# A change to a kernel

A Trainium2 kernel in Tile for eight cores. Each change is traced through the code before it is run; then its result is given, and at the end why.

## The inputs

From the reference program:

~~~python
kernel_name = 'mk_adj_resnorm_d1_adj_512_f7b6cd'
_drawn_inputs = setup_float32
def setup_float32(seed: int = 0):
    np.random.seed(seed)
    _w = jnp.asarray
    def _rec_inputs():
        import jax
        import jax.numpy as jnp
        _gk = jax.random.key(0)
        x = 7.34e-05 + 1 * jax.random.normal(jax.random.fold_in(_gk, 1), (16, 1024, 512), jnp.float32)
        _a = jax.random.bernoulli(jax.random.fold_in(_gk, 2), 0.03125, (1024, 1024))
        _a = jnp.logical_or(_a, jnp.swapaxes(_a, -1, -2))
        _a = jnp.logical_or(_a, jnp.eye(1024, dtype=bool))
        _af = _a.astype(jnp.float32)
        adj = _af
        return x, adj
    x, adj = _rec_inputs()
    def _L0_gnn_setup():
        import jax, jax.numpy as jnp
        import numpy as np
        B, N, D, H = (16, 1025, 512, 8)
        LN_EPS = 1e-05
        def _make_mask(key, n):
            n_proto = n - 1
            adj = jax.random.bernoulli(key, 0.03, (n_proto, n_proto)).astype(jnp.float32)
            adj = jnp.clip(adj + adj.T + jnp.eye(n_proto, dtype=jnp.float32), 0.0, 1.0)
            mask = jnp.zeros((n, n), dtype=jnp.float32)
            mask = mask.at[0, :].set(1.0).at[:, 0].set(1.0)
            mask = mask.at[1:, 1:].set(adj)
            return mask
        key = jax.random.key(0)
        ks = jax.random.split(key, 7)
        s = 1.0 / np.sqrt(D)
        return {'x': jax.random.normal(ks[0], (B, N, D), dtype=jnp.float32), 'w_qkv': jax.random.uniform(ks[1], (D, 3 * D), dtype=jnp.float32, minval=-s, maxval=s), 'w_proj': jax.random.uniform(ks[2], (D, D), dtype=jnp.float32, minval=-s, maxval=s), 'b_proj': jnp.zeros((D,), dtype=jnp.float32), 'ln_gamma': jnp.ones((D,), dtype=jnp.float32), 'ln_beta': jnp.zeros((D,), dtype=jnp.float32), 'attn_mask': _make_mask(ks[3], N)}
    _L0_gnn_all = _L0_gnn_setup()
    _L0_gnn_in = {k: v for k, v in _L0_gnn_all.items() if k in ('w_qkv', 'w_proj', 'b_proj', 'ln_gamma', 'ln_beta', )}
    del _L0_gnn_all
    return {
        "x": x,
        "adj": adj,
        "L0_gnn_w_qkv": _L0_gnn_in["w_qkv"],
        "L0_gnn_w_proj": _L0_gnn_in["w_proj"],
        "L0_gnn_b_proj": _L0_gnn_in["b_proj"],
        "L0_gnn_ln_gamma": _L0_gnn_in["ln_gamma"],
        "L0_gnn_ln_beta": _L0_gnn_in["ln_beta"],
    }
def setup_float32(seed=0):
    import zlib
    import numpy as np
    out = dict(_drawn_inputs(seed))
    spreads = {'L0_gnn_b_proj': (0.0, 0.1), 'L0_gnn_ln_gamma': (1.0, 0.2), 'L0_gnn_ln_beta': (0.0, 0.1)}
    factors = {}
    for name, (base, spread) in spreads.items():
        noise = np.random.default_rng([zlib.crc32(name.encode()), seed]).standard_normal(out[name].shape)
        drawn = base * np.exp(spread * noise) if base else spread * noise
        out[name] = jnp.asarray(drawn.astype(out[name].dtype))
    for name, factor in factors.items():
        out[name] = (out[name] * factor).astype(out[name].dtype)
    return out
def setup_inputs():
    return {k: jnp.asarray(v).astype(jnp.bfloat16) for k, v in setup_float32(0).items()}
~~~

## The kernel

This version passes the check below. Parts that the changes do not touch are left out, as marked.

~~~python
import concourse.bass as bass
import concourse.tile as tile
from concourse import mybir
from concourse.libnrt import ArmIdentity
from concourse.kernels.custom_comms.mesh import tile_mesh_allgather_device
from concourse.kernels.custom_comms.operand import get_peer_info
BF = mybir.dt.bfloat16
F32 = mybir.dt.float32
ALU = mybir.AluOpType
ACTF = mybir.ActivationFunctionType
D = 512
N = 1024
H = 8
HD = 64
NT = 8
KT = 4
EPS = 1e-5
# ... lines 18 to 21 left out
def kernel(tc, ins, outs):
    nc = tc.nc
    x, adj = ins["x"], ins["adj"]
    wqkv, wproj = ins["L0_gnn_w_qkv"], ins["L0_gnn_w_proj"]
    bproj, gam, bet = ins["L0_gnn_b_proj"], ins["L0_gnn_ln_gamma"], ins["L0_gnn_ln_beta"]
    out = outs[0]
    import contextlib
# ... lines 29 to 41 stand in the diff
        wp = const.tile([128, KT, D], BF, name="wp")
        adjb = const.tile([128, N], BF, name="adjb")
        adjbT = const.tile([128, NT * 128], BF, name="adjbT")
        adjT = const.tile([128, 8, NT * 128], BF, name="adjT")
        ident = const.tile([128, 128], BF, name="ident")
        gb = const.tile([128, D], BF, name="gb")
        bb = const.tile([128, D], BF, name="bb")
        be = const.tile([128, D], BF, name="be")
        xr = x[:, :, :].rearrange("b (t p) d -> b p t d", p=128)
        wr = wqkv[:, :].rearrange("(k p) c -> p k c", p=128)
        warm = const.tile([128, 512], BF, name="warm")
        nc.vector.memset(warm[:], 0.0)
        nc.sync.dma_start(out=xs[:, 0, 0:2, :], in_=xr[0, :, 0:2, :])
        nc.scalar.dma_start(out=wq[:, :, 0:2 * D], in_=wr[:, :, 0:2 * D])
        nc.sync.dma_start(out=xs[:, 0, 2:4, :], in_=xr[0, :, 2:4, :])
        nc.sync.dma_start(out=xs[:, 0, 4:8, :], in_=xr[0, :, 4:8, :])
        nc.sync.dma_start(out=adjb[:], in_=adj[:, :])
        nc.sync.dma_start(out=wq[:, :, 2 * D:], in_=wr[:, :, 2 * D:])
        def late_loads():
            nc.scalar.dma_start(out=xs[:, 1, 0:4, :], in_=xr[1, :, 0:4, :])
            nc.scalar.dma_start(out=xs[:, 1, 4:8, :], in_=xr[1, :, 4:8, :])
            nc.scalar.dma_start(out=wp[:], in_=wproj[:, :].rearrange("(k p) c -> p k c", p=128))
            nc.scalar.dma_start(out=gb[:], in_=gam[:].partition_broadcast(128))
            nc.scalar.dma_start(out=bb[:], in_=bproj[:].partition_broadcast(128))
            nc.scalar.dma_start(out=be[:], in_=bet[:].partition_broadcast(128))
        nc.gpsimd.memset(ident[:], 0.0)
        nc.gpsimd.affine_select(
            out=ident[:], in_=ident[:], pattern=[[-1, 128]], compare_op=ALU.not_equal,
            fill=1.0, base=0, channel_multiplier=1,
        )
        xT = [None, None]
        QT = [[None] * 4, [None] * 4]
        KTt = [[None] * 4, [None] * 4]
        V = [const.tile([128, NT, H, HD + 1], BF, name=f"V{b}") for b in range(2)]
        for b in range(2):
# ... lines 77 to 84 stand in the diff
                nc.vector.tensor_reduce(out=s[:, k:k + 1], in_=wp[:, k, :], axis=mybir.AxisListType.X, op=ALU.add)
            nc.vector.tensor_reduce(out=s[:, KT:KT + 1], in_=bb[:], axis=mybir.AxisListType.X, op=ALU.add)
            m = small.tile([128, KT + 1], F32, name="cmean")
            nc.vector.tensor_scalar(out=m[:], in0=s[:], scalar1=-1.0 / D, scalar2=None, op0=ALU.mult)
            for k in range(KT):
                nc.vector.tensor_scalar(out=wpc[:, k, :], in0=wp[:, k, :], scalar1=m[:, k:k + 1], scalar2=None, op0=ALU.add)
            nc.vector.tensor_scalar(out=bbc[:], in0=bb[:], scalar1=m[:, KT:KT + 1], scalar2=None, op0=ALU.add)
        def xpose_x(b, t):
            if t == 0:
                xT[b] = const.tile([128, KT, N], BF, name="xT", tag="xT", bufs=2)
            ps = ps_m.tile([128, KT, 128], BF, name="pxT", tag="m")
            for k in range(KT):
                nc.tensor.transpose(ps[:, k, :], xs[:, b, t, k * 128:(k + 1) * 128], ident[:])
            nc.vector.tensor_copy(xT[b][:, :, t * 128:(t + 1) * 128], ps[:])
        def xpose_adj():
            ps = ps_m.tile([128, NT, 128], BF, name="paT", tag="m")
            for jt in range(NT):
# ... lines 102 to 109 left out
        onesr = const.tile([1, 128], BF, name="onesr")
        nc.gpsimd.memset(quart[:], 0.25)
        nc.gpsimd.memset(onesr[:], 1.0)
        GS = {}
        def x_norm_v(b, t):
            sq = work.tile([128, D], BF, name="sqx", tag="sq")
            nc.vector.scalar_tensor_tensor(out=sq[:], in0=xs[:, b, t, :], scalar=1.0, in1=xs[:, b, t, :],
                                           op0=ALU.mult, op1=ALU.mult, accum_out=ss[:, b, t:t + 1])
        def x_norm(b, t):
            sq = work.tile([128, D], BF, name="sqx", tag="sq")
            nc.scalar.activation(sq[:], xs[:, b, t, :], ACTF.Square, accum_out=ss[:, b, t:t + 1])
        def gram():
            G = ps_s.tile([128, 2, 512], F32, name="pG", tag="S")
            Gv = G[0:64].rearrange("p a (h e) -> p a h e", e=64)
            for w in range(2):
                for h in range(H):
                    c0 = w * D + h * 64
# ... lines 127 to 150 stand in the diff
            r1 = small.tile([64, 1], BF, name="gr1", bufs=1)
            nc.vector.tensor_reduce(out=r1[:], in_=r[:], axis=mybir.AxisListType.X, op=ALU.max)
            GS["r"] = r1
        def gram4():
            l4 = ps_m.tile([1, 64], F32, name="pl4", tag="m")
            nc.tensor.matmul(l4[:], GS["r"][:], ident[0:64, 0:64], start=True, stop=True)
            l1 = small.tile([1, 1], F32, name="gl1", bufs=1)
            nc.vector.tensor_reduce(out=l1[:], in_=l4[:], axis=mybir.AxisListType.X, op=ALU.max)
            nc.gpsimd.tensor_tensor(out=lam[:], in0=l1[:], in1=quart[:], op=ALU.pow)
        def shift1(b):
            m = small.tile([128, 1], BF, name="xm", bufs=1)
            nc.vector.tensor_reduce(out=m[:], in_=ss[:, b, :], axis=mybir.AxisListType.X, op=ALU.max)
            px = ps_m.tile([1, 128], F32, name="pxm", tag="m")
            nc.tensor.matmul(px[:], m[:], ident[:], start=True, stop=True)
            x2 = small.tile([1, 1], F32, name="x2", bufs=1)
            nc.vector.tensor_reduce(out=x2[:], in_=px[:], axis=mybir.AxisListType.X, op=ALU.max)
            GS["x", b] = small.tile([1, 1], BF, name="xl", bufs=1)
            nc.vector.tensor_tensor(out=GS["x", b][:], in0=x2[:], in1=lam[:], op=ALU.mult)
# ... lines 169 to 176 left out
        def proj_qk(b, hp, which, half, damped=True):
            ps = ps_m.tile([128, 512], F32, name="pqk", tag="m")
            c0 = which * D + hp * 128
            for k in range(KT):
                nc.tensor.matmul(ps[:], wq[:, k, c0:c0 + 128], xT[b][:, k, half * 512:(half + 1) * 512],
                                 start=(k == 0), stop=(k == KT - 1))
            L = (QT if which == 0 else KTt)[b]
            if L[hp] is None:
                L[hp] = const.tile([128, N], BF, name=f"QK{which}_{hp}", tag=f"QK{which}_{hp}")
            dst = L[hp]
            if which == 0 and damped:
                nc.scalar.mul(dst[:, half * 512:(half + 1) * 512], ps[:], damp[:, b:b + 1])
            else:
                nc.scalar.copy(dst[:, half * 512:(half + 1) * 512], ps[:])
        def proj_v(b, t):
            ps = ps_m.tile([128, 512], F32, name="pv", tag="m")
            for k in range(KT):
                nc.tensor.matmul(ps[:], xT[b][:, k, t * 128:(t + 1) * 128], wq[:, k, 2 * D:3 * D],
                                 start=(k == 0), stop=(k == KT - 1))
            nc.vector.tensor_copy(V[b][:, t, :, 0:HD], ps[:].rearrange("p (h d) -> p h d", h=H))
        units = [(ch, hp) for ch in range(len(CHUNKS)) for hp in range(4)]
        LASTU = len(units) - 1
        steps = []
        for u, (ch, hp) in enumerate(units):
# ... lines 201 to 203 left out
        PT = {}
        AV = {}
        OS = {}
        OUTC = {}
        def geom(u):
            ch, hp = units[u]
            b, t0, n = CHUNKS[ch]
            return ch, b, hp, t0, n, 128 * n
        def s_group(u, g):
            ch, b, hp, t0, n, w = geom(u)
            if g == 0:
                PT[u] = ptp.tile([128, NT, 2, w], BF, name="PT", tag="PT")
            pt = PT[u]
            per = 512 // w
            pss = []
            for i in range(2):
                j0 = (2 * g + i) * per
                ps = ps_s.tile([128, 2, 512], F32, name="pS", tag="S")
                pv = ps[:].rearrange("p h (a q) -> p h a q", q=w)
                for a in range(per):
                    jt = j0 + a
                    for hh in range(2):
                        nc.tensor.matmul(
                            pv[:, hh, a, :], KTt[b][hp][hh * 64:(hh + 1) * 64, jt * 128:(jt + 1) * 128],
                            QT[b][hp][hh * 64:(hh + 1) * 64, t0 * 128:t0 * 128 + w], start=True, stop=True)
                pss.append((j0, pv))
            for j0, pv in pss:
                if per == 1:
                    nc.scalar.activation(pt[:, j0], pv[:, :, 0, :], ACTF.Exp, scale=0.125)
                else:
                    nc.scalar.activation(pt[:, j0:j0 + per].rearrange("p a h q -> p h a q"), pv, ACTF.Exp, scale=0.125)
        def mask_group(u, g):
# ... lines 236 to 243 stand in the diff
                    pv = PT[u][:, jt].rearrange("p h (r i) -> p h r i", i=128)
                    eng.tensor_tensor(out=pv, in0=pv, in1=mk, op=ALU.mult)
        def av_group(u, g):
# ... lines 247 to 260 stand in the diff
                    OS[ch] = work.tile([128, n, D], BF, name="Osb", tag="Osb", bufs=2)
                o = OS[ch]
                r = small.tile([128, 2, n], F32, name="rz")
                nc.vector.reciprocal(r[:], AV[u][:, :, :, HD])
# ... lines 265 to 387 stand in the diff
        def check_rows():
            m = small.tile([1, 1], F32, name="bmax", bufs=1)
            nc.vector.tensor_reduce(out=m[:], in_=bound[0:1, :], axis=mybir.AxisListType.X, op=ALU.max)
            nc.vector.tensor_scalar(out=okmine[:], in0=m[:].broadcast_to([1, 8]), scalar1=1.0, scalar2=None, op0=ALU.mult)
        def decide():
            m = small.tile([1, 1], F32, name="mall", bufs=1)
            nc.vector.tensor_reduce(out=m[:], in_=okgath[:], axis=mybir.AxisListType.XY, op=ALU.max)
            nc.vector.tensor_scalar(out=badi[:], in0=m[:], scalar1=SAFE, scalar2=None, op0=ALU.is_gt)
        mineb = nc.dram_tensor("slow_mine", [2, N, D], BF, kind="Internal")
        everyb = nc.dram_tensor("slow_every", [8, 2, N, D], BF, kind="Internal")
        def slow_path():
            sm = ptp.tile([128, N], F32, name="sm", tag="PT")
            bias = ptp.tile([128, N], F32, name="bias", tag="PT")
            sc = ptp.tile([128, 3, N], BF, name="sc", tag="PT")
            p, msk = sc[:, 0], sc[:, 1]
            pT = sc[:, 2].rearrange("p (a b) -> p a b", a=NT)
            o = work.tile([128, D], BF, name="Oslow", tag="Osb", bufs=2)
            ot = work.tile([128, D], BF, name="outslow", tag="outc", bufs=2)
            for b in range(2):
# ... lines 407 to 414 left out
                with tc.For_i(0, NT, 1) as r0_:
                    i0 = r0_ * 128
# ... lines 417 to 423 left out
                    qrow = work.tile([128, 4, 128], BF, name="qrow", tag="qrow", bufs=1)
                    for hp in range(4):
                        nc.vector.tensor_copy(qrow[:, hp, :], QT[b][hp][:, bass.ds(i0, 128)])
                    for h in range(H):
                        hp, r0 = h // 2, (h % 2) * 64
                        pS = ps_s.tile([128, 2, 512], F32, name="pSs", tag="S")
                        for half in range(2):
                            nc.tensor.matmul(pS[:, half, :], qrow[r0:r0 + 64, hp, :],
                                             KTt[b][hp][r0:r0 + 64, half * 512:(half + 1) * 512], start=True, stop=True)
                        nc.vector.tensor_tensor(out=sm[:], in0=pS[:].rearrange("p a b -> p (a b)"), in1=bias[:], op=ALU.add)
                        mx = small.tile([128, 1], F32, name="mx")
                        nc.vector.tensor_reduce(out=mx[:], in_=sm[:], axis=mybir.AxisListType.X, op=ALU.max)
                        nb = small.tile([128, 1], F32, name="nb")
                        nc.vector.tensor_scalar(out=nb[:], in0=mx[:], scalar1=-0.125, scalar2=None, op0=ALU.mult)
                        nc.scalar.activation(p, sm[:], ACTF.Exp, scale=0.125, bias=nb[:])
                        nc.vector.tensor_tensor(out=p, in0=p, in1=msk, op=ALU.mult)
                        pp = ps_m.tile([128, NT, 128], BF, name="pp", tag="m")
# ... lines 441 to 447 stand in the diff
                        rr = small.tile([128, 1], F32, name="rr")
                        nc.vector.reciprocal(rr[:], pa[:, HD:HD + 1])
                        nc.vector.tensor_scalar(out=o[:, h * 64:(h + 1) * 64], in0=pa[:, 0:HD], scalar1=rr[:],
# ... lines 451 to 457 stand in the diff
        outr = out[:, :, :].rearrange("(r b) (t p) d -> b t r p d", r=8, p=128)
        outp = out[:, :, :].rearrange("(r b) (t p) d -> b r p t d", r=8, p=128)
        NP_ = len(PIECES)
        with tc.collective(replica_groups=[list(range(8))], shared_outs=[r[:] for r in recv] + [okgath[:], adjT[:]], sems=NP_ + 2) as cc:
            def send(q):
                ch, i0, n = PIECES[q]
                b, t0, _ = CHUNKS[ch]
                t0 += i0
                for arm in tc.SwitchCoreId([mybir.EngineType.Pool, mybir.EngineType.SP], n=128):
                    rank = arm.logical % 8
                    chip = [ArmIdentity(k, n=128) for k in range(int(arm) // 8 * 8, int(arm) // 8 * 8 + 8)]
                    pas = {a.logical % 8: a.pa for a in chip}
                    src = OUTC[ch][:, i0:i0 + n, :]
                    if rank == 0:
                        inc = sum(bin(get_peer_info(pas[r], arm.pa).peer_dma_mask).count("1") for r in range(1, 8))
                        nc.sync.dma_start(out=outp[b, 0][:, t0:t0 + n, :], in_=src)
                        cc.wait_inc(cc.sems[q], inc, acquire=[recv[q][:]])
                        if n > 1:
                            for r in range(1, 8):
                                nc.sync.dma_start(out=outp[b, r][:, t0:t0 + n, :], in_=recv[q][r])
                        else:
                            nc.sync.dma_start(out=outr[b, t0, 1:8], in_=recv[q][1:8, :, 0, :])
                    else:
                        pi = get_peer_info(arm.pa, pas[0])
                        cc.remote_dma(recv[q][rank], src, remote_sem=cc.sems[q], pid=pi.peer_pid,
                                      routing_id=pi.peer_routing_id, dma_engine_mask=pi.peer_dma_mask)
# ... lines 484 to 486 left out
            def add(dl, cost, f, *a, est=0):
                heapq.heappush(bg, (dl, cnt[0], cost, f, a, est))
                cnt[0] += 1
            def pop(s):
                for i, t in enumerate(sorted(bg)):
                    if t[5] <= s:
                        bg.remove(t)
                        heapq.heapify(bg)
                        t[3](*t[4])
                        return t[2]
                return None
# ... lines 498 to 504 stand in the diff
                xpose_x(0, 1)
                x_norm(0, 0)
                x_norm(0, 1)
                gram()
# ... lines 509 to 543 stand in the diff
                timed = {}
                def at(s, cost, f, *a):
                    timed.setdefault(s, []).append((cost, f, a))
                def gather_flag():
                    check_rows()
# ... lines 549 to 555 stand in the diff
                    add(18 + 2 * t, 1.05, proj_v, 1, t, est=10)
                at(18, 0.1, shift1, 1)
                at(19, 0.1, shift2, 1)
                at(22, 0.0, gather_flag)
                at(56, 0.0, decide)
                at(12, 0.0, center_proj)
# ... lines 562 to 564 left out
                for s in range(nstep + LAG):
                    lag = LAG if s < 48 else (3 if s < 61 else 2)
                    n = 0
                    while w_ <= s - lag and w_ < nstep and n < 2:
                        av_at.setdefault(s, []).append(w_)
# ... lines 570 to 572 left out
                for s in range(nstep + 2):
# ... lines 574 to 576 left out
                        s_group(*steps[s][:2])
                    if 0 < s <= nstep:
                        mask_group(*steps[s - 1][:2])
                    for w_ in av_at.get(s, []):
                        u, g, n = steps[w_]
                        av_group(u, g)
# ... lines 583 to 607 stand in the diff
                    credit = min(credit + 1.0, 1.0)
                    while bg and credit > 0:
                        r_ = pop(s)
                        if r_ is None:
# ... lines 612 to 619 stand in the diff
            slow_path()
~~~

## The check

Each version is built for the chip and then run in the instruction-level simulator with its race detector on. The run must end, and the outputs must be finite and agree with the reference within bounds. A version can fail by a data race, a semaphore race, a deadlock, NaN or inf, wrong values, a read of memory that it has not written, or a refusal by the build. The simulator fills memory that was never written with NaN and refuses most reads of bytes that still belong to an earlier tile. Tile gives a tile its slot at its first write; tiles of one tag take their slots in the order in which the code first writes them, while other ready work may be reordered; a deadlock over slots is found when the kernel is built.

## Change 1, to the kernel above

~~~diff
--- before.py
+++ after.py
@@ -29,13 +29,13 @@
     with contextlib.ExitStack() as st:
         const = st.enter_context(tc.tile_pool(name="const", bufs=1))
         ptp = st.enter_context(tc.tile_pool(name="ptp", bufs=3))
-        work = st.enter_context(tc.tile_pool(name="work", bufs=3))
+        work = st.enter_context(tc.tile_pool(name="work", bufs=2))
         small = st.enter_context(tc.tile_pool(name="small", bufs=8))
         ps_s = st.enter_context(tc.tile_pool(name="ps_s", bufs=2, space=bass.MemoryType.PSUM))
         ps_av = st.enter_context(tc.tile_pool(name="ps_av", bufs=1, space=bass.MemoryType.PSUM))
         ps_m = st.enter_context(tc.tile_pool(name="ps_m", bufs=2, space=bass.MemoryType.PSUM))
-        CHUNKS = [(0, 0, 4), (0, 4, 4), (1, 0, 4), (1, 4, 2), (1, 6, 2)]
-        PIECES = [(0, 0, 4), (1, 0, 4), (2, 0, 4), (3, 0, 2), (4, 0, 1), (4, 1, 1)]
+        CHUNKS = [(0, 0, 4), (0, 4, 4), (1, 0, 4), (1, 4, 2), (1, 6, 1), (1, 7, 1)]
+        PIECES = [(0, 0, 4), (1, 0, 4), (2, 0, 4), (3, 0, 2), (4, 0, 1), (5, 0, 1)]
         recv = [nc.dram_tensor(f"recv{q}", [8, 128, n, D], BF, kind="Internal") for q, (_, _, n) in enumerate(PIECES)]
         xs = const.tile([128, 2, NT, D], BF, name="xs")
         wq = const.tile([128, KT, 3 * D], BF, name="wq")
@@ -77,8 +77,7 @@
             nc.gpsimd.memset(V[b][:, :, :, HD:HD + 1], 1.0)
         mhalf = const.tile([128, 1], F32, name="mhalf")
         nc.gpsimd.memset(mhalf[:], -0.5)
-        wpc = const.tile([128, KT, D], BF, name="wpc")
-        bbc = const.tile([128, D], BF, name="bbc")
+        wpc, bbc = wp, bb
         def center_proj():
             s = small.tile([128, KT + 1], F32, name="csum")
             for k in range(KT):
@@ -127,24 +126,24 @@
                     for k in range(KT):
                         nc.tensor.matmul(Gv[:, w, h, :], wq[:, k, c0:c0 + 64], wq[:, k, c0:c0 + 64],
                                          start=(k == 0), stop=(k == KT - 1))
-            GS["g"] = const.tile([64, 2, H, 64], BF, name="Gs")
-            nc.vector.tensor_copy(GS["g"][:, 0], Gv[:, 0])
-            nc.scalar.copy(GS["g"][:, 1], Gv[:, 1])
+            GS["g"] = [const.tile([64, H, 64], BF, name=f"Gs{w}") for w in range(2)]
+            nc.vector.tensor_copy(GS["g"][0][:], Gv[:, 0])
+            nc.scalar.copy(GS["g"][1][:], Gv[:, 1])
         def gram2():
             g = GS["g"]
             A = ps_s.tile([128, 2, 512], F32, name="pA", tag="S")
             Av = A[0:64].rearrange("p a (h e) -> p a h e", e=64)
             for w in range(2):
                 for h in range(H):
-                    nc.tensor.matmul(Av[:, w, h, :], g[:, w, h, :], g[:, 1 - w, h, :], start=True, stop=True)
-            GS["a"] = const.tile([64, 2, H, 64], BF, name="As")
-            nc.vector.tensor_copy(GS["a"][:, 0], Av[:, 0])
-            nc.scalar.copy(GS["a"][:, 1], Av[:, 1])
+                    nc.tensor.matmul(Av[:, w, h, :], g[w][:, h, :], g[1 - w][:, h, :], start=True, stop=True)
+            GS["a"] = [const.tile([64, H, 64], BF, name=f"As{w}") for w in range(2)]
+            nc.vector.tensor_copy(GS["a"][0][:], Av[:, 0])
+            nc.scalar.copy(GS["a"][1][:], Av[:, 1])
         def gram3():
             a_ = GS["a"]
             A2 = ps_m.tile([128, H, 64], F32, name="pA2", tag="m")
             for h in range(H):
-                nc.tensor.matmul(A2[0:64, h, :], a_[:, 1, h, :], a_[:, 0, h, :], start=True, stop=True)
+                nc.tensor.matmul(A2[0:64, h, :], a_[1][:, h, :], a_[0][:, h, :], start=True, stop=True)
             r = small.tile([64, H], F32, name="gr", bufs=1)
             nc.vector.tensor_reduce(out=r[:], in_=A2[0:64], axis=mybir.AxisListType.X, op=ALU.add,
                                     apply_absolute_value=True)
@@ -236,8 +235,14 @@
             ch, b, hp, t0, n, w = geom(u)
             per = 512 // w
             for i in range(2):
-                on_pool = i == 1 and u < LASTU - 1 and (g < 3 if n == 4 else g == 0)
+                on_pool = i == 1 and (g < 3 if n == 4 else g == 0 and n == 2)
                 eng = nc.gpsimd if on_pool else nc.vector
+                if n == 1:
+                    j0 = i * per
+                    mk = adjT[:, t0, j0 * 128:(j0 + per) * 128].rearrange("p (a i) -> p a i", i=128)
+                    pv = PT[u][:, j0:j0 + per]
+                    eng.tensor_tensor(out=pv, in0=pv, in1=mk.unsqueeze(2).broadcast_to([128, per, 2, 128]), op=ALU.mult)
+                    continue
                 for a in range(per):
                     jt = (2 * g + i) * per + a
                     mk = adjT[:, t0:t0 + n, jt * 128:(jt + 1) * 128].unsqueeze(1).broadcast_to([128, 2, n, 128])
@@ -247,14 +252,17 @@
             ch, b, hp, t0, n, w = geom(u)
             per = 512 // w
             if g == 0:
-                pav = ps_av.tile([128, 2, 512], F32, name="pAV", tag="av")
+                if n == 4:
+                    pav = ps_av.tile([128, 2, 512], F32, name="pAV", tag="av", offset=0)
+                else:
+                    pav = ps_av.tile([128, 2, 256], F32, name="pAV", tag=f"av{u % 2}", offset=2048 * (u % 2))
                 AV[u] = pav[:, :, 0:n * (HD + 1)].rearrange("p h (i d) -> p h i d", d=HD + 1)
             for jt in range(2 * g * per, 2 * (g + 1) * per):
                 for hh in range(2):
                     for it in range(n):
                         nc.tensor.matmul(
                             AV[u][:, hh, it, :], PT[u][:, jt, hh, it * 128:(it + 1) * 128],
-                            V[b][:, jt, hp * 2 + hh, :], start=(jt == 0 and it == 0), stop=(jt == NT - 1),
+                            V[b][:, jt, hp * 2 + hh, :], start=(jt == 0 and it == 0 and (n == 4 or hh == 0)), stop=(jt == NT - 1),
                             skip_group_check=True)
             if g == n - 1:
                 if hp == 0:
@@ -265,123 +273,124 @@
                 ov = o[:, :, hp * 128:(hp + 1) * 128].rearrange("p i (h d) -> p h i d", h=2)
                 nc.vector.tensor_tensor(out=ov, in0=AV[u][:, :, :, 0:HD],
                                         in1=r[:].unsqueeze(3).broadcast_to([128, 2, n, HD]), op=ALU.mult)
-        def rsqrt(o, v):
-            ve = small.tile([128, 1], F32, name="ve")
+        onef = const.tile([128, 1], F32, name="onef")
+        nc.gpsimd.memset(onef[:], 1.0)
+        def rsqrt(o, v, n):
+            ve = small.tile([128, n], F32, name="ve")
             nc.vector.tensor_scalar(out=ve[:], in0=v, scalar1=EPS, scalar2=None, op0=ALU.add)
-            nc.gpsimd.tensor_tensor(out=o[:], in0=ve[:], in1=mhalf[:], op=ALU.pow)
-        def finish_T(o_t):
-            pT = ps_m.tile([128, KT, 128], BF, name="pOT", tag="m")
-            for k in range(KT):
-                nc.tensor.transpose(pT[:, k, :], o_t[:, k * 128:(k + 1) * 128], ident[:])
-            oT = work.tile([128, KT, 128], BF, name="oT", tag="oT")
-            nc.vector.tensor_copy(oT[:], pT[:])
-            return oT
-        def finish(oT, x_t):
-            ps = ps_m.tile([128, D], F32, name="pO", tag="m")
-            for k in range(KT):
-                nc.tensor.matmul(ps[:], oT[:, k, :], wpc[:, k, :], start=(k == 0), stop=(k == KT - 1))
-            oc = work.tile([128, D], BF, name="oc", tag="oc", bufs=4)
-            nc.vector.tensor_tensor(out=oc[:], in0=ps[:], in1=bbc[:], op=ALU.add)
-            sq = work.tile([128, D], BF, name="sq", tag="sq")
-            var = small.tile([128, 1], F32, name="var")
-            nc.scalar.activation(sq[:], oc[:], ACTF.Square, scale=float(D) ** -0.5, accum_out=var[:])
-            xb = work.tile([128, D], BF, name="xb", tag="xb", bufs=4)
-            nc.gpsimd.tensor_tensor(out=xb[:], in0=x_t, in1=be[:], op=ALU.add)
-            return dict(oc=oc, var=var, xb=xb)
-        def ln1(L):
-            L["rstd"] = small.tile([128, 1], F32, name="rstd")
-            rsqrt(L["rstd"], L["var"][:])
-        def ln2(L):
-            oc, xb = L["oc"], L["xb"]
-            w = work.tile([128, D], BF, name="w", tag="w")
-            nc.vector.tensor_scalar(out=w[:], in0=gb[:], scalar1=L["rstd"][:], scalar2=1.0, op0=ALU.mult, op1=ALU.add)
+            nc.gpsimd.tensor_tensor(out=o, in0=ve[:], in1=mhalf[:].broadcast_to([128, n]), op=ALU.pow)
+        LN = {}
+        def ln_T(key, tiles, evac):
+            n = len(tiles)
+            pT = ps_m.tile([128, n, KT, 128], BF, name="pOT", tag="m")
+            for i, o_t in enumerate(tiles):
+                for k in range(KT):
+                    nc.tensor.transpose(pT[:, i, k, :], o_t[:, k * 128:(k + 1) * 128], ident[:])
+            oT = work.tile([128, n, KT, 128], BF, name="oT", tag="oT")
+            if evac == "act":
+                nc.scalar.copy(oT[:], pT[:])
+            else:
+                nc.vector.tensor_copy(oT[:], pT[:])
+            LN[key] = dict(oT=oT, n=n)
+        def ln_proj(key, x_t, pe_bias):
+            L = LN[key]
+            n = L["n"]
+            oc = work.tile([128, n, D], BF, name="oc", tag="oc")
+            var = small.tile([128, n], F32, name="var")
+            for i in range(n):
+                ps = ps_m.tile([128, D], F32, name="pO", tag="m")
+                if pe_bias:
+                    nc.tensor.matmul(ps[:], onesr[:], bbc[0:1, :], start=True, stop=False)
+                for k in range(KT):
+                    nc.tensor.matmul(ps[:], L["oT"][:, i, k, :], wpc[:, k, :], start=(k == 0 and not pe_bias),
+                                     stop=(k == KT - 1))
+                if pe_bias:
+                    nc.scalar.copy(oc[:, i, :], ps[:])
+                else:
+                    nc.vector.tensor_tensor(out=oc[:, i, :], in0=ps[:], in1=bbc[:], op=ALU.add)
+                sq = work.tile([128, D], BF, name="sq", tag="sq")
+                nc.scalar.activation(sq[:], oc[:, i, :], ACTF.Square, scale=float(D) ** -0.5, accum_out=var[:, i:i + 1])
+            xb = work.tile([128, n, D], BF, name="xb", tag="xb")
+            nc.gpsimd.tensor_tensor(out=xb[:], in0=x_t, in1=be[:].unsqueeze(1).broadcast_to([128, n, D]), op=ALU.add)
+            L.update(oc=oc, var=var, xb=xb)
+        def ln1(key):
+            L = LN[key]
+            L["rstd"] = small.tile([128, L["n"]], F32, name="rstd")
+            rsqrt(L["rstd"][:], L["var"][:], L["n"])
+        def ln2(key):
+            L = LN[key]
+            oc, xb, n = L["oc"], L["xb"], L["n"]
+            w = work.tile([128, n, D], BF, name="w", tag="w", bufs=2)
+            for i in range(n):
+                nc.vector.tensor_scalar(out=w[:, i, :], in0=gb[:], scalar1=L["rstd"][:, i:i + 1], scalar2=1.0,
+                                        op0=ALU.mult, op1=ALU.add)
             nc.vector.tensor_tensor(out=w[:], in0=oc[:], in1=w[:], op=ALU.mult)
             nc.vector.tensor_tensor(out=xb[:], in0=w[:], in1=xb[:], op=ALU.add)
-            stt = small.tile([128, 6], F32, name="stt")
-            nc.vector.bn_stats(out=stt[:], in_=xb[:])
-            mv = small.tile([128, 2], F32, name="mv")
-            nc.vector.bn_aggr(out=mv[:], in_=stt[:])
+            ln_stats(L)
+        def ln_stats(L):
+            n = L["n"]
+            stt = small.tile([128, n, 6], F32, name="stt")
+            mv = small.tile([128, n, 2], F32, name="mv")
+            for i in range(n):
+                nc.vector.bn_stats(out=stt[:, i, :], in_=L["xb"][:, i, :])
+            for i in range(n):
+                nc.vector.bn_aggr(out=mv[:, i, :], in_=stt[:, i, :])
             L["mv"] = mv
-            L["rs2"] = small.tile([128, 1], F32, name="rs2")
-            rsqrt(L["rs2"], mv[:, 1:2])
-        def ln3(L, out_t):
-            nc.vector.tensor_scalar(out=out_t, in0=L["xb"][:], scalar1=L["mv"][:, 0:1], scalar2=L["rs2"][:],
-                                    op0=ALU.subtract, op1=ALU.mult)
-        def finish_all(oT, x_t, out_t):
-            L = finish(oT, x_t)
-            ln1(L)
-            ln2(L)
-            ln3(L, out_t)
-        OT = {}
-        def out_T(ch, it):
-            OT[ch, it] = finish_T(OS[ch][:, it, :])
-        LN = {}
-        def out_proj(ch, it):
-            b, t0, n = CHUNKS[ch]
-            LN[ch, it] = finish(OT[ch, it], xs[:, b, t0 + it, :])
-        def outc(ch, it):
-            if it == 0:
-                OUTC[ch] = work.tile([128, CHUNKS[ch][2], D], BF, name="outc", tag="outc", bufs=2)
-            return OUTC[ch][:, it, :]
-        def out_ln(ph, ch, it):
-            L = LN[ch, it]
+            L["rs2"] = small.tile([128, n], F32, name="rs2")
+            rsqrt(L["rs2"][:], mv[:, :, 1], n)
+        def ln3(key, out_t):
+            L = LN[key]
+            for i in range(L["n"]):
+                nc.vector.tensor_scalar(out=out_t[:, i, :], in0=L["xb"][:, i, :], scalar1=L["mv"][:, i, 0:1],
+                                        scalar2=L["rs2"][:, i:i + 1], op0=ALU.subtract, op1=ALU.mult)
+        def c_T(ch, i0, n, evac="dve"):
+            ln_T((ch, i0), [OS[ch][:, i0 + i, :] for i in range(n)], evac)
+        def c_proj(ch, i0, n, pe_bias=False):
+            b, t0, _ = CHUNKS[ch]
+            ln_proj((ch, i0), xs[:, b, t0 + i0:t0 + i0 + n, :], pe_bias)
+        def c_ln(ph, ch, i0, n):
             if ph == 1:
-                ln1(L)
+                ln1((ch, i0))
             elif ph == 2:
-                ln2(L)
+                ln2((ch, i0))
             else:
-                ln3(L, outc(ch, it))
+                if i0 == 0:
+                    OUTC[ch] = work.tile([128, CHUNKS[ch][2], D], BF, name="outc", tag="outc", bufs=2)
+                ln3((ch, i0), OUTC[ch][:, i0:i0 + n, :])
         def tail(ch):
-            b, t0, n = CHUNKS[ch]
-            Ls = []
-            pTs, oTs, pOs = [], [], []
-            for it in range(n):
-                xb = work.tile([128, D], BF, name="xb", tag="xb", bufs=4)
-                nc.gpsimd.tensor_tensor(out=xb[:], in0=xs[:, b, t0 + it, :], in1=be[:], op=ALU.add)
-                Ls.append(dict(xb=xb))
-            for it in range(n):
-                pT = ps_m.tile([128, KT, 128], BF, name="pOT", tag="m")
-                for k in range(KT):
-                    nc.tensor.transpose(pT[:, k, :], OS[ch][:, it, k * 128:(k + 1) * 128], ident[:])
-                pTs.append(pT)
-            for it in range(n):
-                oT = work.tile([128, KT, 128], BF, name="oT", tag="oT")
-                if it % 2 == 0:
-                    nc.vector.tensor_copy(oT[:], pTs[it][:])
+            b, t0, _ = CHUNKS[ch]
+            xb = work.tile([128, 1, D], BF, name="xb", tag="xb")
+            nc.gpsimd.tensor_tensor(out=xb[:, 0, :], in0=xs[:, b, t0, :], in1=be[:], op=ALU.add)
+            ps = ps_m.tile([128, D], F32, name="pOl", tag="m")
+            nc.tensor.matmul(ps[:], onesr[:], bbc[0:1, :], start=True, stop=False)
+            oT = work.tile([128, KT, 128], BF, name="oTl", tag="oT")
+            oTb = work.tile([128, 128], BF, name="oTb", tag="oTb", bufs=1)
+            for k0, k1 in ((0, KT - 1), (KT - 1, KT)):
+                pT = ps_m.tile([128, KT, 128], BF, name="pOT", tag="m") if k0 == 0 else ps_s.tile([128, KT, 128], BF, name="pOTb", tag="S")
+                for k in range(k0, k1):
+                    nc.tensor.transpose(pT[:, k, :], OS[ch][:, 0, k * 128:(k + 1) * 128], ident[:])
+                if k0 == 0:
+                    nc.scalar.copy(oT[:, 0:k1, :], pT[:, 0:k1, :])
                 else:
-                    nc.scalar.copy(oT[:], pTs[it][:])
-                oTs.append(oT)
-            for it in range(n):
-                ps = ps_s.tile([128, 2, 512], F32, name="pOl", tag="S")[:, 0, :]
-                nc.tensor.matmul(ps, onesr[:], bbc[0:1, :], start=True, stop=False)
-                for k in range(KT):
-                    nc.tensor.matmul(ps, oTs[it][:, k, :], wpc[:, k, :], start=False, stop=(k == KT - 1))
-                pOs.append(ps)
-            for it in range(n):
-                sq = work.tile([128, D], BF, name="sq", tag="sq")
-                Ls[it]["var"] = small.tile([128, 1], F32, name="var")
-                nc.scalar.activation(sq[:], pOs[it], ACTF.Square, scale=float(D) ** -0.5, accum_out=Ls[it]["var"][:])
-            for it in range(n):
-                ln1(Ls[it])
-            ws = []
-            for it in range(n):
-                w = work.tile([128, D], BF, name="w", tag="w")
-                nc.vector.tensor_scalar(out=w[:], in0=gb[:], scalar1=Ls[it]["rstd"][:], scalar2=1.0, op0=ALU.mult, op1=ALU.add)
-                ws.append(w)
-            for it in range(n):
-                w, xb = ws[it], Ls[it]["xb"]
-                nc.vector.tensor_tensor(out=w[:], in0=pOs[it], in1=w[:], op=ALU.mult)
-                nc.vector.tensor_tensor(out=xb[:], in0=w[:], in1=xb[:], op=ALU.add)
-                stt = small.tile([128, 6], F32, name="stt")
-                nc.vector.bn_stats(out=stt[:], in_=xb[:])
-                mv = small.tile([128, 2], F32, name="mv")
-                nc.vector.bn_aggr(out=mv[:], in_=stt[:])
-                Ls[it]["mv"] = mv
-                Ls[it]["rs2"] = small.tile([128, 1], F32, name="rs2")
-                rsqrt(Ls[it]["rs2"], mv[:, 1:2])
-                if it > 0:
-                    ln3(Ls[it - 1], outc(ch, it - 1))
-            ln3(Ls[n - 1], outc(ch, n - 1))
+                    nc.vector.tensor_copy(oTb[:], pT[:, k0, :])
+                for k in range(k0, k1):
+                    nc.tensor.matmul(ps[:], oT[:, k, :] if k0 == 0 else oTb[:], wpc[:, k, :], start=False, stop=(k == KT - 1))
+            var = small.tile([128, 1], F32, name="var")
+            sq = work.tile([128, D], BF, name="sq", tag="sq")
+            nc.scalar.activation(sq[:], ps[:], ACTF.Square, scale=float(D) ** -0.5, accum_out=var[:])
+            og = work.tile([128, D], BF, name="og", tag="oc")
+            nc.vector.tensor_tensor(out=og[:], in0=ps[:], in1=gb[:], op=ALU.mult)
+            xo = work.tile([128, D], BF, name="xo", tag="w", bufs=2)
+            nc.vector.tensor_tensor(out=xo[:], in0=ps[:], in1=xb[:, 0, :], op=ALU.add)
+            ve = small.tile([128, 1], F32, name="vel")
+            nc.gpsimd.tensor_scalar(out=ve[:], in0=var[:], scalar1=EPS, scalar2=0.0, op0=ALU.add, op1=ALU.add)
+            rstd = small.tile([128, 1], F32, name="rstd")
+            nc.gpsimd.tensor_tensor(out=rstd[:], in0=ve[:], in1=mhalf[:], op=ALU.pow)
+            nc.vector.scalar_tensor_tensor(out=xb[:, 0, :], in0=og[:], scalar=rstd[:], in1=xo[:], op0=ALU.mult, op1=ALU.add)
+            L = dict(xb=xb, n=1)
+            ln_stats(L)
+            LN[ch, 0] = L
+            c_ln(3, ch, 0, 1)
         okgath = const.tile([1, 8, 8], F32, name="okgath")
         okmine = const.tile([1, 8], F32, name="okmine")
         badi = const.tile([1, 1], mybir.dt.int32, name="badi")
@@ -441,7 +450,7 @@
                         for jt in range(NT):
                             nc.tensor.transpose(pp[:, jt, :], sc[:, 0, jt * 128:(jt + 1) * 128], ident[:])
                         nc.vector.tensor_copy(pT, pp[:])
-                        pa = ps_av.tile([128, HD + 1], F32, name="pas", tag="av")
+                        pa = ps_av.tile([128, HD + 1], F32, name="pas", tag="pas", offset=0)
                         for jt in range(NT):
                             nc.tensor.matmul(pa[:], sc[:, 2, jt * 128:(jt + 1) * 128], V[b][:, jt, h, :],
                                              start=(jt == 0), stop=(jt == NT - 1))
@@ -451,7 +460,11 @@
                                                 scalar2=None, op0=ALU.mult)
                     xrow = work.tile([128, D], BF, name="xrow", tag="xrow", bufs=1)
                     nc.sync.dma_start(out=xrow[:], in_=x[b, bass.ds(i0, 128), :])
-                    finish_all(finish_T(o), xrow[:], ot[:])
+                    ln_T("slow", [o], "dve")
+                    ln_proj("slow", xrow[:].unsqueeze(1), False)
+                    ln1("slow")
+                    ln2("slow")
+                    ln3("slow", ot[:].unsqueeze(1))
                     nc.sync.dma_start(out=mineb[b, bass.ds(i0, 128), :], in_=ot[:])
             tile_mesh_allgather_device(tc, everyb[:], mineb[:], replica_groups=[list(range(8))])
             nc.sync.dma_start(out=out[:, :, :].rearrange("(r b) n d -> r b n d", r=8), in_=everyb[:])
@@ -498,7 +511,7 @@
             LAG = 5
             ET = mybir.EngineType
             with tc.manual_schedule(engines={ET.PE, ET.DVE, ET.Activation, ET.Pool}):
-                pw = ps_av.tile([128, 512], F32, name="pw", tag="av")
+                pw = ps_av.tile([128, 512], F32, name="pw", tag="pw", offset=0)
                 for i in range(9):
                     nc.tensor.matmul(pw[:], warm[:, 0:128], warm[:], start=(i == 0), stop=(i == 8))
                 xpose_x(0, 0)
@@ -509,35 +522,41 @@
                 xpose_x(0, 2)
                 xpose_x(0, 3)
                 x_norm(0, 2)
+                x_norm_v(0, 3)
                 proj_qk(0, 0, 1, 0)
                 gram2()
-                x_norm_v(0, 3)
+                proj_qk(0, 1, 1, 0)
                 xpose_x(0, 4)
                 xpose_x(0, 5)
                 x_norm(0, 4)
-                x_norm(0, 5)
+                x_norm_v(0, 5)
                 gram3()
+                proj_qk(0, 2, 1, 0)
                 xpose_x(0, 6)
+                xpose_x(0, 7)
+                x_norm(0, 6)
+                x_norm_v(0, 7)
                 gram4()
-                x_norm_v(0, 6)
-                xpose_x(0, 7)
-                x_norm(0, 7)
-                shift1(0)
                 proj_qk(0, 0, 1, 1)
                 xpose_adj()
                 cc.remote_dma_broadcast_einops(adjT[:], adjbT[:], remote_sem=cc.sems[NP_ + 1], repeat="R p f -> S p R f")
                 cc.wait_inc(cc.sems[NP_ + 1], 16, acquire=[adjT[:]])
+                shift1(0)
+                proj_v(0, 0)
+                proj_qk(0, 3, 1, 0)
                 shift2(0)
+                proj_v(0, 1)
                 proj_qk(0, 0, 0, 0)
                 late_loads()
-                proj_v(0, 0)
-                proj_v(0, 1)
+                proj_v(0, 2)
+                proj_v(0, 3)
                 for b in range(2):
                     for hp in range(4):
                         s0 = b * 32 + hp * 4
                         e_ = s0 - 11 if b else 0
                         if not (b == 0 and hp == 0):
-                            add(s0 - 1, 1.05, proj_qk, b, hp, 1, 0, est=e_)
+                            if b:
+                                add(s0 - 1, 1.05, proj_qk, b, hp, 1, 0, est=e_)
                             add(s0 - 1, 1.05, proj_qk, b, hp, 0, 0, est=e_)
                             add(s0 + 1, 1.05, proj_qk, b, hp, 1, 1, est=e_)
                         add(s0 + 15 if b == 0 else 46 + 2 * hp, 1.05, proj_qk, b, hp, 0, 1, est=e_)
@@ -549,7 +568,7 @@
                     cc.remote_dma_broadcast_einops(okgath[:], okmine[:], remote_sem=cc.sems[NP_], repeat="R p f -> S p R f")
                     cc.wait_inc(cc.sems[NP_], 16, acquire=[okgath[:]])
                 for t in range(8):
-                    if t > 1:
+                    if t > 3:
                         add(LAG + t // 2 - 1, 1.05, proj_v, 0, t)
                     at(8 + t, 0.3, xpose_x, 1, t)
                     at(8 + t, 0.0, x_norm, 1, t)
@@ -583,25 +602,31 @@
                         ch, hp = units[u]
                         if g == n - 1 and hp == 3:
                             if ch < 2:
-                                for it in range(4):
-                                    t0 = s + 2 + 2 * it
-                                    for d, cost, f, a_ in ((0, 0.3, out_T, ()), (2, 1.05, out_proj, ()), (3, 0, out_ln, (1,)),
-                                                           (5, 0, out_ln, (2,)), (7, 0, out_ln, (3,))):
-                                        at(t0 + d, cost, f, *a_, ch, it)
-                                at(s + 16, 0.0, send, ch)
-                            elif ch == 2:
-                                for it in range(4):
-                                    t0 = s + 1 + it
-                                    for d, cost, f, a_ in ((0, 0.3, out_T, ()), (1, 1.05, out_proj, ()), (2, 0, out_ln, (1,)),
-                                                           (3, 0, out_ln, (2,)), (4, 0, out_ln, (3,))):
-                                        at(t0 + d, cost, f, *a_, ch, it)
-                                at(s + 10, 0.0, send, ch)
-                            elif ch == 3:
-                                for d, cost, f, a_ in ((1, 0.3, out_T, ()), (2, 1.05, out_proj, ()), (3, 0, out_ln, (1,)),
-                                                       (4, 0, out_ln, (2,)), (5, 0, out_ln, (3,))):
-                                    for it in range(2):
-                                        at(s + d, cost, f, *a_, ch, it)
-                                at(s + 6, 0.0, send, ch)
+                                for i0 in (0, 2):
+                                    t0 = s + 2 + 3 * i0
+                                    at(t0, 0.6, c_T, ch, i0, 2)
+                                    at(t0 + 2, 2.1, c_proj, ch, i0, 2)
+                                    at(t0 + 4, 0.0, c_ln, 1, ch, i0, 2)
+                                    at(t0 + 6, 0.0, c_ln, 2, ch, i0, 2)
+                                    at(t0 + 8, 0.0, c_ln, 3, ch, i0, 2)
+                                at(s + 18, 0.0, send, ch)
+                            elif ch < 4:
+                                for i0 in range(0, CHUNKS[ch][2], 2):
+                                    t0 = s + 1 + i0
+                                    k = min(2, CHUNKS[ch][2])
+                                    at(t0, 0.3 * k, c_T, ch, i0, k, "act")
+                                    at(t0 + 1, 1.3 * k, c_proj, ch, i0, k, True)
+                                    at(t0 + 2, 0.0, c_ln, 1, ch, i0, k)
+                                    at(t0 + 3, 0.0, c_ln, 2, ch, i0, k)
+                                    at(t0 + 4, 0.0, c_ln, 3, ch, i0, k)
+                                at(t0 + 5, 0.0, send, ch)
+                            elif ch == 4:
+                                at(s + 1, 0.3, c_T, ch, 0, 1, "act")
+                                at(s + 1, 1.3, c_proj, ch, 0, 1, True)
+                                at(s + 2, 0.0, c_ln, 1, ch, 0, 1)
+                                at(s + 2, 0.0, c_ln, 2, ch, 0, 1)
+                                at(s + 3, 0.0, c_ln, 3, ch, 0, 1)
+                                at(s + 3, 0.0, send, ch)
                     for cost, f, a_ in timed.pop(s, []):
                         f(*a_)
                         credit -= cost
@@ -612,8 +637,7 @@
                             break
                         credit -= r_
                 assert not bg and not timed, (bg, timed)
-                tail(4)
-                send(4)
+                tail(5)
                 send(5)
         bad = nc.values_load(badi[:], min_val=0, max_val=1, skip_runtime_bounds_check_because="the result of a comparison is 0 or 1")
         with tc.If(bad != 0):
~~~

### Trace

1. The hunks, in order.
 - `work` goes from 3 to 2 default buffers. The last chunk (1,6,2) splits into (1,6,1) and (1,7,1), and `PIECES` follows.
 - `wpc, bbc = wp, bb`: centering is now in place.
 - `Gs`/`As` become two tiles each, one per half.
 - `mask_group` gains an n==1 branch and a new `on_pool`.
 - `av_group`: PSUM tiles in `ps_av` carry `offset=`; for n<4 one 2048-byte bank per unit, alternating; the start flag changes.
 - The epilogue is rewritten: `ln_T`, `ln_proj`, `ln1`..`ln3` over up to two row tiles, and a new one-tile `tail`. Tags include oT, oc, xb, w, sq, oTb, outc, m, S.
 - The slow path uses tag `pas` at offset 0 and the new helpers.
 - The prologue is reordered: three K halves and V tiles 2 and 3 move out of `bg`; `pw` gets offset 0.
 - The timed schedule for chunk ends changes; `send(4)` moves into the loop; `tail(5)` ends it.

2. Chunks and steps. n=4 gives w=512, per=1, 4 groups; n=2 gives per=2, 2 groups; n=1 gives w=128, per=4, one group covering jt 0..7. Units 0-11 take 48 steps, 12-15 take 8, 16-19 take 4 and 20-23 take 4. That is 64, as before (48 + 8*2). The lines that build `steps` are left out, but `g == n - 1` and `steps[w_]` yielding `u, g, n` agree with n groups. `PIECES` stays at six, so `sems=NP_ + 2` is unchanged. Pieces 4 and 5 have t0 = 6+0 and 7+0 with n=1 and take the same `outr` branch. Closed.

3. In-place centering. `s` is reduced from `wp` and `bb` before any write, then `m` is added with identical input and output patterns. Could anything read uncentered `wp` later? The printed uses are `wpc`/`bbc` only, all after step 12 (first `c_proj` at 24). The load is in `late_loads`, before. Closed.

4. Gram. `g[w][:, h, :]` and `g[1 - w][:, h, :]` are [64,64] from tiles that the two copies fill. `Gs0`/`Gs1` have distinct names, as `V0`/`V1` do in the same one-buffer pool. The DVE and ACT copies read different banks of `pG`. `gram3` uses `a_[1]` and `a_[0]` as before. Closed.

5. Mask, n==1. g=0, so j0 = 0 or 4; `adjT[:, t0, j0*128:(j0+4)*128]` is [128,4,128], broadcast over two heads to [128,4,2,128], matching `PT[u][:, j0:j0 + per]`. `on_pool` is false at n=1; for n=2 it is g==0, i==1. Every jt is masked once.

6. AV banks. For n=4 each hh sits in its own bank (260 of 512 columns) and `start` fires at jt=0, it=0 for both hh. For n<4 the tile is [128,2,256] F32 = 2048 bytes, one bank; for n=2 hh=0 is at columns 0..129, hh=1 at 256..385. Would hh=1 accumulate on stale data? Its first matmul has start False, but the hh=0, it=0 matmul was issued first with start True. The Trainium skill's PSUM page says such a matmul clears the bits of the whole bank, and a later one without it overwrites clear columns. Columns are disjoint, and a second start would have wiped hh=0's bits; the new condition avoids that. Correct.

7. Overlays. `av` covers bytes 0-4095, `av0` 0-2047, `av1` 2048-4095, `pw` and `pas` from 0. Unit 12 (av0) and unit 13 (av1) both follow unit 11, whose reciprocal and multiply are emitted first; unit 12 is even, so offset 0. `ps_s` holds four banks, `ps_av` two, `ps_m` two: eight. How the pool orders overlapping offset tiles is not printed. The code order puts every old reader before the new writer, so no cycle shows, but the ordering wait itself rests on the builder.

8. PT ring of 3 with one-step units. AV steps: s=48 runs w43,44; s=49 w45,46; s=50 w47; then w=s-3 until s=60 (w57); s=61 w58,59; s=65 w63. Unit 18's first write is `exp` at s=58, and its slot belongs to unit 15, last read by w55, also at s=58 and emitted after `s_group`. Units 19, 20 and 21 show the same inversion. Is it a deadlock? The slot's first write is on ACT; the releasing reader is on PE. PE at s=58 runs S(58) matmuls, which need only `exp`(57), then av(55), which needs the mask of 55 emitted at s=56. ACT then proceeds. At s=59 S(59) needs `exp`(58), which needs av(55), already ahead of it on PE. At s=61 `exp`(61) needs av(58), whose mask was emitted at s=59. No instruction on PE ahead of the reader waits on the stalled `exp`. No cycle; only a stall.

9. Background queue. Every b=0 K half 0 still exists: hp 0..3 are called directly, after `xpose_x(0, 0..3)`; `if b:` drops only those from `add`. V 0..3 are direct, 4..7 queued. By hand, with one credit a step, K half 1 of (1, hp2) pops at the end of s=42 while `s_group` needs it at the start of s=42. Is that a late write? Its deadline is 41. The old code by the same count would pop Q half 0 of (0, hp2) after s=8 needed it, yet it passes, so the left-out lines before `s_group` must enforce deadlines. Closed on that.

10. Prologue. Norms: tiles 0,1,2,4,6 on ACT, 3,5,7 on DVE; all eight `ss` columns are written before `shift1(0)`, and `lam` by `gram4` before it. `proj_qk(0, 0, 1, 1)` follows `xpose_x(0, 7)`. The `adjT` broadcast still precedes its wait and does not depend on `shift1`.

11. Timed work. Chunk ends are s=20, 36, 50, 58, 61. Sends fall at 38, 54, 58, 64, 64; nothing exceeds 65, so the assert holds. OS[4] (s=59) needs OS[2], read by 53; OS[5] (s=62) needs OS[3], read at 59. OUTC[4] (64) needs send(2) at 58; OUTC[5] needs send(3) at 64. xb for chunk 3 (60) needs (2,0), done at 55; chunk 4 (62) needs (2,2), done at 57; tail needs chunk 3's `ln3` at 63. oT and oc follow the same order. Pool reaches send(4) after the `rs2` pow of chunk 4 at 63, so DVE can finish `ln3`.

12. Epilogue shapes. pT is [128,2,4,128] bf16 = 2048 bytes, one bank; `mv[:, :, 1]` is [128,n], matching ve; scalars are [128,1]. The bias matmul has K=1 with `onesr` and starts the group.

13. Tail. `ps` and `pT` take both "m" slots, `pOTb` an "S" slot. oT 0..2 and oTb are written before use. og*rstd + xo = oc*gamma*rstd + oc + x + beta, the same formula. Each DVE op has at most one PSUM input; Pool touches only SBUF. ACT and DVE reads of `ps` share a bank, which Tile serializes.

14. Space. `work` printed tags go from 17 to 18.25 KiB; 5 KiB of `wpc`/`bbc` vanish. It shrinks.

15. Weighing. No printed line yields a fault. The riskiest access is the offset overlay in `ps_av`, closed for values by `(n == 4 or hh == 0)` and for order by the preceding reciprocal and multiply; the PT inversion closes by PE reaching av first. The forecast is a pass, with the remaining doubt on the builder's handling of `offset`.

Verdict before the run: it passes the check (chance of passing: 82 in 100).

### Result

The version passed the check.

## Why change 1 passed

A near version was refused by the build:

~~~text
ValueError: Not enough space for pool "small" with 3.78125 kb per partition, max_allocated=0 in MemoryType.SB. There was 0.28125 kb per partition left
Pool allocated at kernel.py:41
~~~

From that version to this one:

~~~diff
--- before.py
+++ after.py
@@ -30,5 +30,5 @@
         const = st.enter_context(tc.tile_pool(name="const", bufs=1))
         ptp = st.enter_context(tc.tile_pool(name="ptp", bufs=3))
-        work = st.enter_context(tc.tile_pool(name="work", bufs=3))
+        work = st.enter_context(tc.tile_pool(name="work", bufs=2))
         small = st.enter_context(tc.tile_pool(name="small", bufs=8))
         ps_s = st.enter_context(tc.tile_pool(name="ps_s", bufs=2, space=bass.MemoryType.PSUM))
@@ -78,6 +78,5 @@
         mhalf = const.tile([128, 1], F32, name="mhalf")
         nc.gpsimd.memset(mhalf[:], -0.5)
-        wpc = const.tile([128, KT, D], BF, name="wpc")
-        bbc = const.tile([128, D], BF, name="bbc")
+        wpc, bbc = wp, bb
         def center_proj():
             s = small.tile([128, KT + 1], F32, name="csum")
~~~

The place that could break is the SBUF total. The rewritten epilogue holds two row tiles per `work` tile. `oT`, `oc` and `xb` are up to 2 KiB per buffer per partition, `sq` is 1 KiB, and `w` is pinned by `bufs=2`.

The near version was refused because pool "small" asked for 3.78125 KiB with 0.28125 left, 3.5 KiB short. That message names only the pool that did not fit; the storage that the repair frees sits in `work` and `const`.

Two edits separate the versions. `bufs=2` on `work` drops one buffer of each default tag: 2+2+2+1 = 7 KiB by printed shapes. `wpc, bbc = wp, bb` drops 4 KiB and 1 KiB. Together they free 12 KiB, leaving about 8.5 KiB after the deficit. Either alone exceeds 3.5 KiB by printed shapes, but neither was run alone.

The parent fitted with `bufs=3` and separate `wpc`, `bbc`; its epilogue tiles were one row tile wide: sq, oT, w, oc and xb took 17 KiB, against 25.25 KiB with oTb in the near version.

Sharing storage is sound in value: `center_proj` reduces every slice before `tensor_scalar` rewrites it in place, and the first `c_proj` comes at step 24. The rule that pools must fit SBUF comes from the message.

On a chip. No chip run of this version is shown, and a pass in the simulator leaves that open.

The trace in hindsight. The forecast was right. Step 14 decided the matter the near version exposes, with step 3 closing the in-place write.

Step 14 is false in "`work` printed tags go from 17 to 18.25 KiB": those sums cover sq, oT, w, oc, xb and oTb only. Osb, outc, qrow and xrow add 18 KiB, so printed tags go from 35 to 36.25 KiB. The rise of 1.25 KiB and the net shrink hold.

Step 9 closed on left-out lines before `s_group`, a guess. Step 7 left the ordering of `offset=` tiles to the builder; step 15 ranked it riskiest. The pass settles these for the simulator, as it does step 8's claim of no cycle.

To carry over. When a change widens the tiles of a multi-buffered pool, multiply each tag by its buffer count and net that against storage freed elsewhere; the pool named in a space error may be only the last one placed.
